# A change to a kernel

A Trainium2 kernel in raw Bass. Each change is traced through the code before it is run; then its result is given, and at the end why.

## The inputs

From the reference program:

~~~python
kernel_name = 'mk_adj_preln_d1_adj_768_d8fa71'
_drawn_inputs = setup_inputs
def setup_inputs(seed: int = 0):
    np.random.seed(seed)
    _w = jnp.asarray
    def _rec_inputs():
        import jax
        import jax.numpy as jnp
        _gk = jax.random.key(seed)
        x = -0.0004039 + 1 * jax.random.normal(jax.random.fold_in(_gk, 1), (128, 64, 768), jnp.float32)
        _w = (1.0 + jnp.arange(64, dtype=jnp.float32)) ** -0.5
        _w = _w / _w.mean()
        _pij = jnp.clip(0.125 * _w[:, None] * _w[None, :], 0.0, 1.0)
        _a = jax.random.uniform(jax.random.fold_in(_gk, 2), (128, 64, 64)) < _pij
        _af = _a.astype(jnp.float32)
        adj = _af
        return x, adj
    x, adj = _rec_inputs()
    def _L0_gnn_setup():
        import jax, jax.numpy as jnp
        import numpy as np
        B, S, H, L = (32, 512, 768, 2)
        def _layer_norm(z, a, b, eps=0.001):
            mu = jnp.mean(z, axis=-1, keepdims=True)
            sigma = jnp.std(z, axis=-1, keepdims=True, ddof=1)
            return (z - mu) / (sigma + eps) * a + b
        key = jax.random.key(seed)
        ks = jax.random.split(key, 6)
        hidden_state = jax.random.normal(ks[0], (B, S, H), dtype=jnp.float32)
        adjacency_matrix = (jax.random.uniform(ks[1], (B, S, S)) < 0.2).astype(jnp.float32)
        W_left = 0.05 * jax.random.normal(ks[2], (L, H, H), dtype=jnp.float32)
        W_right = 0.05 * jax.random.normal(ks[3], (L, H, H), dtype=jnp.float32)
        W_lin = 0.05 * jax.random.normal(ks[4], (L, H, H), dtype=jnp.float32)
        b_lin = jnp.zeros((L, H), dtype=jnp.float32)
        ln_a = jnp.ones((L, H), dtype=jnp.float32)
        ln_b = jnp.zeros((L, H), dtype=jnp.float32)
        return {'hidden_state': hidden_state, 'adjacency_matrix': adjacency_matrix, 'W_left': W_left, 'W_right': W_right, 'W_lin': W_lin, 'b_lin': b_lin, 'ln_a': ln_a, 'ln_b': ln_b}
    _L0_gnn_all = _L0_gnn_setup()
    _L0_gnn_in = {k: v for k, v in _L0_gnn_all.items() if k in ('W_left', 'W_right', 'W_lin', 'b_lin', 'ln_a', 'ln_b', )}
    del _L0_gnn_all
    return {
        "x": x,
        "adj": adj,
        "L0_gnn_W_left": _L0_gnn_in["W_left"],
        "L0_gnn_W_right": _L0_gnn_in["W_right"],
        "L0_gnn_W_lin": _L0_gnn_in["W_lin"],
        "L0_gnn_b_lin": _L0_gnn_in["b_lin"],
        "L0_gnn_ln_a": _L0_gnn_in["ln_a"],
        "L0_gnn_ln_b": _L0_gnn_in["ln_b"],
    }
def setup_inputs(seed=0):
    import zlib
    import numpy as np
    out = dict(_drawn_inputs(seed))
    spreads = {'L0_gnn_b_lin': (0.0, 0.1), 'L0_gnn_ln_a': (1.0, 0.2), 'L0_gnn_ln_b': (0.0, 0.1)}
    factors = {}
    for name, (base, spread) in spreads.items():
        noise = np.random.default_rng([zlib.crc32(name.encode()), seed]).standard_normal(out[name].shape)
        drawn = base * np.exp(spread * noise) if base else spread * noise
        out[name] = jnp.asarray(drawn.astype(out[name].dtype))
    for name, factor in factors.items():
        out[name] = (out[name] * factor).astype(out[name].dtype)
    return out
~~~

## The kernel

This version passes the check below. Parts that the changes do not touch are left out, as marked.

~~~python
from contextlib import ExitStack
import concourse.bass as bass
from concourse import mybir
P = 128
F32 = mybir.dt.float32
F16 = mybir.dt.float16
ALU = mybir.AluOpType
ACT = mybir.ActivationFunctionType
W_SCALE = 2.0 ** 6
ATT_SCALE = 2.0 ** 11
LN_X_EPS = 1e-5
LN_EPS = 1e-3
DEN_EPS = 1e-10
def wait(eng, sem, count):
    if isinstance(count, int) and count <= 0:
        return
    eng.wait_ge(sem, count)
def build(nc, x, adj, adjt, wt, b_lin, ln_a, ln_b, out):
    GRAPHS, S, _ = adj.shape
    H = x.shape[1]
    K = H // P
    HALF = H // 2
    PAIRS = 4
    ROWS = PAIRS * P
    GG = 2 * PAIRS
    NGROUP = GRAPHS // GG
    ITER = NGROUP // 2
    TEMPER_INV = 1.0 / float(H) ** 0.5
    STD_FIX = (H / (H - 1.0)) ** 0.5
    MB = 2 * K
    VH = 2 * PAIRS
    X_STEP = 7
    WCH = 6 * K
    WSLOT = 4
    with ExitStack() as ctx:
        def sb(name, shape, dt=F32):
            return ctx.enter_context(nc.sbuf_tensor(name, shape, dt))
        def sem(name):
            return ctx.enter_context(nc.semaphore(name))
        w_hi = [sb(f"w_hi{m}", [P, K, H], F16) for m in range(6)]
        w_lo = [sb(f"w_lo{m}", [P, K, H], F16) for m in range(6)]
        ht_hi = [sb(f"ht_hi{i}", [P, K, ROWS], F16) for i in range(2)]
        ht_lo = [sb(f"ht_lo{i}", [P, K, ROWS], F16) for i in range(2)]
# ... lines 44 to 49 left out
        norm_rows = [sb(f"norm_rows{i}", [P, H]) for i in range(2)]
        res_rows = [sb(f"res_rows{i}", [P, H]) for i in range(2)]
        x_in = [sb(f"x_in{i}", [P, H]) for i in range(2)]
        h_hi = [sb(f"h_hi{i}", [P, H], F16) for i in range(2)]
        h_lo = [sb(f"h_lo{i}", [P, H], F16) for i in range(2)]
# ... lines 55 to 70 left out
        x_var = sb("x_var", [P, PAIRS])
        x_scale = sb("x_scale", [P, PAIRS])
        x_bias = sb("x_bias", [P, PAIRS])
        c_bn = sb("c_bn", [P, PAIRS, 2, 6])
        c_mv = sb("c_mv", [P, PAIRS, 2])
        c_sd = sb("c_sd", [P, PAIRS])
        c_den = sb("c_den", [P, PAIRS])
        c_scale = sb("c_scale", [P, PAIRS])
        carrier = sb("carrier", [P, 1])
        c_bias = sb("c_bias", [P, PAIRS])
        w_stage = [t[:] for t in (res_rows[0], res_rows[1], norm_rows[0], norm_rows[1])]
        for t in (v_hi, v_lo):
            halves = t[:].rearrange("p a h -> p (a h)").bitcast(F32)
            w_stage += [halves[:, 0:H], halves[:, H:2 * H]]
        x_stage = []
        for t in (ht_hi[1], ht_lo[1]):
            halves = t[:].rearrange("p a h -> p (a h)").bitcast(F32)
            x_stage += [halves[:, 0:H], halves[:, H:2 * H]]
        ps_w = [ctx.enter_context(nc.psum_tensor(f"ps_w{i}", [P, 512], F32)) for i in range(4)]
        ps_s = ctx.enter_context(nc.psum_tensor("ps_s", [P, GG, S], F32))
        ps_s_flat = ps_s[:].rearrange("p g r -> p (g r)")
        ps_x = ctx.enter_context(nc.psum_tensor("ps_x", [P, 512], F32))
        ps_c = [ctx.enter_context(nc.psum_tensor(f"ps_c{i}", [P, 512], F32)) for i in range(2)]
# ... lines 94 to 110 left out
        s_x_bias = sem("x_bias_done")
        s_x_norm = sem("x_norm_done")
# ... lines 113 to 137 left out
        s_c_scale = sem("c_scale_done")
        s_c_bias = sem("c_bias_done")
        s_norm = sem("norm_done")
        s_na = sem("norm_times_a_done")
        s_nb = sem("norm_plus_b_done")
        s_h_hi = sem("h_hi_done")
        s_h_lo = sem("h_lo_done")
        s_final = sem("final_done")
        s_ht = [sem(f"ht_in{i}") for i in range(2)]
        s_carrier = sem("sync_carrier")
        def all_units(eng, unit):
            unit(0, 0)
            with eng.Fori(0, ITER - 1) as i:
                unit(1, i)
                unit(2, i)
                unit(3, i)
                unit(0, i + 1)
            unit(1, ITER - 1)
            unit(2, ITER - 1)
            unit(3, ITER - 1)
        def has_context(pos, it):
            return not (pos == 0 and isinstance(it, int) and it == 0)
        def transposes(pos):
            return pos in (1, 2)
        def finals(pos, it):
            return pos in (0, 3) and has_context(pos, it)
        def is_last(pos, it):
            return pos == 3 and isinstance(it, int) and it == ITER - 1
        def last_banks(p):
            return (ps_c[0], ps_c[1]) if p % 2 == 0 else (ps_s_flat, ps_x)
        def final_group(pos, it):
            return 2 * it if pos == 3 else 2 * it - 1
        def prepares(pos, it):
            return pos == 0 or (pos == 3 and not (isinstance(it, int) and it == ITER - 1))
        def prepared_group(pos, it):
            return 2 * it + 1 if pos == 0 else 2 * it + 2
        w_slot = [c % (2 * WSLOT) if c < 4 * WSLOT else c % WSLOT for c in range(WCH)]
        w_before = [max([b for b in range(c) if w_slot[b] == w_slot[c]], default=-1) for c in range(WCH)]
        w_turn = [1 if c < WSLOT else w_slot[WSLOT:c + 1].count(w_slot[c]) for c in range(WCH)]
        w_in = s_w_first + [s_w[w_slot[c]] for c in range(WSLOT, WCH)]
        def load_weights(eng, c):
            wait(eng, s_w_lo, w_before[c] + 1)
            m, k = c // K, c % K
            eng.dma_start(w_stage[w_slot[c]], wt[m, k * P:(k + 1) * P, :]).then_inc(w_in[c], 16)
        def first_unit_chunks(step):
            before = lambda i: 2 * K + i + min(max(i - 4, 0), 4)
            return list(range(before(step), before(step + 1))) if 0 <= step < MB + VH else []
        assert sum(len(first_unit_chunks(i)) for i in range(MB + VH)) == WCH - 2 * K
        FIRST_ORDER = [(0, 0), (1, 0)]
        for o in range(K - 2):
            FIRST_ORDER += [(o, 1), (o + 2, 0)]
        FIRST_ORDER += [(K - 2, 1), (K - 1, 1)]
        def m_block(first, j):
            if not first:
                return j // 2, j % 2, ps_w[j % 4], j + 1
            o, side = FIRST_ORDER[j]
            return o, side, (ps_w + ps_c)[o] if side == 0 else ps_w[o % 2], K * side + o + 1
        def m_read(first, o, side):
            return FIRST_ORDER.index((o, side)) + 1 if first else 2 * o + side + 1
        block = ctx.enter_context(nc.Block())
        @block.sync
        def _(sp):
            def load_x(g, n, q):
                wait(sp, s_h_lo, PAIRS * (n + 1) + max(q - 1, 0))
                sp.dma_start(x_in[q % 2][:], x[bass.ds(g * ROWS + q * P, P), :]).then_inc(s_x_in[q % 2], 16)
            def load_res(G, p):
                wait(sp, s_out[p % 2], 32 * G + 16 * (p // 2))
                sp.dma_start(res_rows[p % 2][:], x[bass.ds(G * ROWS + p * P, P), :]).then_inc(s_res_in[p % 2], 16)
            def store(G, p):
                wait(sp, s_final, PAIRS * G + p + 1)
                sp.dma_start(out[bass.ds(G * ROWS + p * P, P), :], res_rows[p % 2][:]).then_inc(s_out[p % 2], 16)
            def transpose(u, p):
                for src, dst in ((h_hi, ht_hi), (h_lo, ht_lo)):
                    sp.dma_start_transpose(dst[u % 2][:, :, p * P:(p + 1) * P], src[p % 2][:]
                                           ).then_inc(s_ht[p % 2], 16)
            def transpose_next(pos, it, p):
                n = 4 * it + pos
                sp.wait_ge(s_h_lo, PAIRS * (n + 1) + p + 1)
                sp.sem_inc(s_carrier, 1)
                if p == 0 and has_context(pos, it):
                    sp.wait_ge(s_v, VH * n)
                    sp.sem_inc(s_carrier, 1)
                transpose(pos + 1, p)
            def load_adj(pos, it):
                n = 4 * it + pos
                g = 2 * it + pos % 2
                wait(sp, s_um, n)
                sp.dma_start(mask[0:S, :, :], adjt[bass.ds(g * GG, GG), :, :].rearrange("g j i -> j g i")
                             ).then_inc(s_adj_in, 16)
                sp.dma_start(mask[S:P, :, :], adj[bass.ds(g * GG, GG), :, :].rearrange("g j i -> j g i")
                             ).then_inc(s_adj_in, 16)
                wait(sp, s_e, 2 * n)
                of_pair = adjt[bass.ds(g * GG, GG), :, :].rearrange("(p s) j i -> s j p i", s=2)
                for s in range(2):
                    sp.dma_start(adj_e[s * S:(s + 1) * S, :, :], of_pair[s]).then_inc(s_adje_in, 16)
            def unit(pos, it):
                load_adj(pos, it)
                fin, pre = finals(pos, it), prepares(pos, it)
                G, g = final_group(pos, it), prepared_group(pos, it)
                n = 4 * it + pos
                if transposes(pos):
                    for p in range(PAIRS):
                        transpose_next(pos, it, p)
                if pre:
                    load_x(g, n, 0)
                    load_x(g, n, 1)
                if fin:
                    if pos == 3:
                        wait(sp, s_w_lo, WCH)
                    load_res(G, 0)
                    load_res(G, 1)
                    store(G, 0)
                    load_res(G, 2)
                    store(G, 1)
                    load_res(G, 3)
                    store(G, 2)
                    store(G, 3)
                if pre:
                    for p in range(PAIRS):
                        transpose_next(pos, it, p)
                        if p + 2 < PAIRS:
                            load_x(g, n, p + 2)
            for q in range(PAIRS):
                sp.dma_start(x_stage[q], x[q * P:(q + 1) * P, :]).then_inc(s_x0_in[q], 16)
                if q % 2 == 1:
                    for c in range(q - 1, q + 1):
                        load_weights(sp, c)
            for p in range(PAIRS):
                sp.wait_ge(s_h_lo, p + 1)
                transpose(0, p)
            for l in range(2):
                sp.dma_start(b_lin_bc[l][:], b_lin[l:l + 1, :].broadcast_to([P, H])).then_inc(s_const, 16)
                sp.dma_start(a_bc[l][:], ln_a[l:l + 1, :].broadcast_to([P, H])).then_inc(s_const, 16)
                sp.dma_start(b_bc[l][:], ln_b[l:l + 1, :].broadcast_to([P, H])).then_inc(s_const, 16)
            all_units(sp, unit)
            G = NGROUP - 1
            load_res(G, 0)
            load_res(G, 1)
            for p in range(PAIRS):
# ... lines 277 to 279 left out
            for i in range(2):
                wait(sp, s_out[i], 32 * NGROUP)
        @block.gpsimd
        def _(pool):
            steps = [0]
            def finish(ins):
                steps[0] += 1
                ins.then_inc(s_setup, 1)
                pool.wait_ge(s_setup, steps[0])
            finish(nc.gpsimd.memset(half_pow[:], 0.5))
            finish(nc.gpsimd.memset(neg_half_pow[:], -0.5))
            finish(nc.gpsimd.memset(tri[:], 1.0))
            finish(nc.gpsimd.affine_select(out=tri[0:S, :], in_=tri[0:S, :], compare_op=ALU.is_ge, fill=0.0,
                                           base=0, pattern=[[-1, S]], channel_multiplier=1))
            finish(nc.gpsimd.affine_select(out=tri[S:P, :], in_=tri[S:P, :], compare_op=ALU.is_gt, fill=0.0,
                                           base=0, pattern=[[1, S]], channel_multiplier=-1))
            finish(nc.gpsimd.memset(block_ones[:], 0.0))
            finish(nc.gpsimd.memset(block_ones[0:S, 0:S], 1.0))
            finish(nc.gpsimd.memset(block_ones[S:P, S:P], 1.0))
            def x_stats(g, q):
                pool.wait_ge(s_x_var, PAIRS * g + q + 1)
                nc.gpsimd.tensor_tensor(x_scale[:, q:q + 1], x_var[:, q:q + 1], neg_half_pow[:], ALU.pow
                                        ).then_inc(s_x_scale, 1)
            def context_stats(c, p):
                pool.wait_ge(s_c_mv, c + 1)
                nc.gpsimd.tensor_tensor(c_sd[:, p:p + 1], c_mv[:, p, 1:2], half_pow[:], ALU.pow).then_inc(s_c_sd, 1)
            prepared = [None] * WCH
            for q in range(PAIRS):
                prepared[first_unit_chunks(X_STEP + 2 * q)[0] + WSLOT - 1] = q
            def unit(pos, it):
                n = 4 * it + pos
                pool.wait_ge(s_adj_in, 32 * n + 32)
                nc.gpsimd.tensor_tensor(mask[:], mask[:], tri[:].unsqueeze(1).broadcast_to([P, GG, S]),
                                        ALU.mult).then_inc(s_mask, 1)
                if not has_context(pos, it):
                    for c in range(2 * K, WCH):
                        load_weights(pool, c)
                        if prepared[c] is not None:
                            x_stats(prepared_group(pos, it), prepared[c])
                    return
                for p in range(PAIRS):
                    context_stats(4 * (n - 1) + p, p)
                if prepares(pos, it):
                    for q in range(PAIRS):
                        x_stats(prepared_group(pos, it), q)
            for q in range(PAIRS):
                x_stats(0, q)
            for c in range(WSLOT, 2 * K):
                load_weights(pool, c)
            all_units(pool, unit)
            for p in range(PAIRS):
                context_stats(4 * (4 * ITER - 1) + p, p)
        @block.scalar
        def _(act):
            def split_weights(c):
                m, k = c // K, c % K
                act.wait_ge(w_in[c], 16 * w_turn[c])
                nc.scalar.activation(w_hi[m][:, k, :], w_stage[w_slot[c]], ACT.Copy, scale=W_SCALE
                                     ).then_inc(s_w_hi, 1)
            def x_norm(g, q):
                rows = x_stage[q] if isinstance(g, int) and g == 0 else x_in[q % 2][:]
                act.wait_ge(s_x_bias, PAIRS * g + q + 1)
                nc.scalar.activation(rows, rows, ACT.Relu, scale=x_scale[:, q:q + 1], bias=x_bias[:, q:q + 1]
                                     ).then_inc(s_x_norm, 1)
                return rows
            def h_hi_part(rows, u, p):
                wait(act, s_ht[p % 2], 32 * (2 * u + p // 2))
                nc.scalar.activation(h_hi[p % 2][:], rows, ACT.Relu).then_inc(s_h_hi, 1)
            def x_hi(g, u, q):
                rows = x_norm(g, q)
                act.wait_ge(s_x_norm, PAIRS * g + q + 1)
                h_hi_part(rows, u, q)
            def norm(c, p, slot_wait, banks=ps_c):
                if p >= 2:
                    act.wait_ge(*slot_wait)
                act.wait_ge(s_c_bias, c + 1)
                for i in range(2):
                    ins = nc.scalar.activation(norm_rows[p % 2][:, i * HALF:(i + 1) * HALF], banks[i][:, 0:HALF],
                                               ACT.Identity, scale=c_scale[:, p:p + 1], bias=c_bias[:, p:p + 1])
                ins.then_inc(s_norm, 1)
            def last_norm(p):
                norm(4 * (4 * ITER - 1) + p, p, (s_final, PAIRS * (NGROUP - 1) + p - 1), last_banks(p))
            def prepare(pos, it, step):
                q = (step - X_STEP) // 2
                if prepares(pos, it) and 0 <= q < PAIRS and (step - X_STEP) % 2 == 1:
                    x_hi(prepared_group(pos, it), 4 * it + pos + 1, q)
            def unit(pos, it):
                n = 4 * it + pos
                first = isinstance(it, int) and n == 0
                for j in range(MB):
                    o, side, bank, ended = m_block(first, j)
                    act.wait_ge(s_m, MB * n + ended)
                    if side == 0:
                        wait(act, s_s, K * n + o - 1)
                    nc.scalar.activation(mt_hi[o % 2][:, :, side, :],
                                         bank[:].rearrange("f (g r) -> f g r", r=S), ACT.Copy,
                                         scale=1.0 / W_SCALE).then_inc(s_m_hi, 1)
                    if transposes(pos) and j in (3, 5, 7, 9):
                        p = (j - 3) // 2
                        act.wait_ge(s_nb, 4 * (n - 1) + p + 1)
                        h_hi_part(norm_rows[p % 2][:], n + 1, p)
                    if has_context(pos, it) and j in (2, 4, 6, 8):
                        if pos == 1:
                            act.wait_ge(s_w_lo, WCH)
                        p = j // 2 - 1
                        norm(4 * (n - 1) + p, p,
                             (s_final, PAIRS * final_group(pos, it) + p - 1) if finals(pos, it) else
                             (s_h_lo, PAIRS * (n + 1) + p - 1))
                    prepare(pos, it, j)
                    if first:
                        for c in first_unit_chunks(j):
                            split_weights(c)
                for h in range(VH):
                    act.wait_ge(s_v_sum, VH * n + h + 1)
                    if h == 0:
                        wait(act, s_av, 4 * n)
                    nc.scalar.activation(v_hi[:, h // 2, (h % 2) * HALF:(h % 2 + 1) * HALF], v_sum[h % 2][:],
                                         ACT.Copy).then_inc(s_v_hi, 1)
                    if h == 0:
                        act.wait_ge(s_um, n + 1)
                        nc.scalar.copy(u_shift[0:S, :, :], um[S:P, 0::2, :]).then_inc(s_shift, 1)
                        nc.scalar.copy(u_shift[S:P, :, :], um[0:S, 1::2, :]).then_inc(s_shift, 1)
                        act.wait_ge(s_u, 2 * n + 2)
                        nc.scalar.activation(e_t[:], u_shift[:], ACT.Exp, scale=TEMPER_INV).then_inc(s_exp, 1)
                    prepare(pos, it, MB + h)
                    if first:
                        for c in first_unit_chunks(MB + h):
                            split_weights(c)
                    if is_last(pos, it) and h == VH - 1:
                        last_norm(0)
            x_hi(0, 0, 0)
            split_weights(0)
            x_hi(0, 0, 1)
            split_weights(1)
            x_hi(0, 0, 2)
            split_weights(2)
            x_hi(0, 0, 3)
            split_weights(3)
            for c in range(4, 2 * K):
                split_weights(c)
            act.wait_ge(s_const, 6 * 16)
            all_units(act, unit)
            for p in range(1, PAIRS):
                last_norm(p)
        @block.vector
        def _(dve):
            def carry_wait():
                nc.vector.memset(carrier[:], 0.0)
            def split_weights(c):
                m, k = c // K, c % K
                dve.wait_ge(s_w_hi, c + 1)
                nc.vector.scalar_tensor_tensor(w_lo[m][:, k, :], w_stage[w_slot[c]], W_SCALE, w_hi[m][:, k, :],
                                               ALU.mult, ALU.subtract).then_inc(s_w_lo, 1)
            def x_row_stats(g, q):
                if isinstance(g, int) and g == 0:
                    rows = x_stage[q]
                    dve.wait_ge(s_x0_in[q], 16)
                else:
                    rows = x_in[q % 2][:]
                    dve.wait_ge(s_x_in[q % 2], 32 * g + 16 * (q // 2) - 16)
                for i in range(2):
                    nc.vector.bn_stats(x_bn[:, q, i, :], rows[:, i * HALF:(i + 1) * HALF]).then_inc(s_x_bn, 1)
                dve.wait_ge(s_x_bn, 8 * g + 2 * q + 2)
                carry_wait()
                nc.vector.bn_aggr(x_mv[:, q, :], x_bn[:, q, :, :].rearrange("p a b -> p (a b)")).then_inc(s_x_mv, 1)
                dve.wait_ge(s_x_mv, PAIRS * g + q + 1)
                nc.vector.tensor_scalar(x_var[:, q:q + 1], x_mv[:, q, 1:2], LN_X_EPS, None, ALU.add
                                        ).then_inc(s_x_var, 1)
            def x_shift(g, q):
                dve.wait_ge(s_x_scale, PAIRS * g + q + 1)
                nc.vector.scalar_tensor_tensor(x_bias[:, q:q + 1], x_mv[:, q, 0:1], -1.0, x_scale[:, q:q + 1],
                                               ALU.mult, ALU.mult).then_inc(s_x_bias, 1)
            def h_lo_part(rows, u, p):
                dve.wait_ge(s_h_hi, PAIRS * u + p + 1)
                nc.vector.scalar_tensor_tensor(h_lo[p % 2][:], rows, 0.0, h_hi[p % 2][:],
                                               ALU.max, ALU.subtract).then_inc(s_h_lo, 1)
            def context_stats(c, p, banks=ps_c):
                dve.wait_ge(s_av, c + 1)
                for i in range(2):
                    nc.vector.bn_stats(c_bn[:, p, i, :], banks[i][:, 0:HALF]).then_inc(s_c_bn, 1)
                dve.wait_ge(s_c_bn, 2 * c + 2)
                carry_wait()
                nc.vector.bn_aggr(c_mv[:, p, :], c_bn[:, p, :, :].rearrange("p a b -> p (a b)")).then_inc(s_c_mv, 1)
            def context_scale(c, p):
                dve.wait_ge(s_c_sd, c + 1)
                nc.vector.tensor_scalar(c_den[:, p:p + 1], c_sd[:, p:p + 1], STD_FIX, LN_EPS * ATT_SCALE,
                                        ALU.mult, ALU.add).then_inc(s_c_den, 1)
                dve.wait_ge(s_c_den, c + 1)
                nc.vector.reciprocal(c_scale[:, p:p + 1], c_den[:, p:p + 1]).then_inc(s_c_scale, 1)
                dve.wait_ge(s_c_scale, c + 1)
                nc.vector.scalar_tensor_tensor(c_bias[:, p:p + 1], c_mv[:, p, 0:1], -1.0, c_scale[:, p:p + 1],
                                               ALU.mult, ALU.mult).then_inc(s_c_bias, 1)
            def affine(c, p, layer):
                rows = norm_rows[p % 2]
                dve.wait_ge(s_norm, c + 1)
                nc.vector.tensor_tensor(rows[:], rows[:], a_bc[layer][:], ALU.mult).then_inc(s_na, 1)
                dve.wait_ge(s_na, c + 1)
                nc.vector.tensor_tensor(rows[:], rows[:], b_bc[layer][:], ALU.add).then_inc(s_nb, 1)
            def final(c, G, p):
                affine(c, p, 1)
                res = res_rows[p % 2]
                dve.wait_ge(s_nb, c + 1)
                dve.wait_ge(s_res_in[p % 2], 32 * G + 16 * (p // 2) + 16)
                nc.vector.scalar_tensor_tensor(res[:], norm_rows[p % 2][:], 0.0, res[:], ALU.max, ALU.add
                                               ).then_inc(s_final, 1)
            def v_lo_part(n, h):
                dve.wait_ge(s_v_hi, VH * n + h + 1)
                at = slice((h % 2) * HALF, (h % 2 + 1) * HALF)
                nc.vector.tensor_tensor(v_lo[:, h // 2, at], v_sum[h % 2][:], v_hi[:, h // 2, at], ALU.subtract
                                        ).then_inc(s_v_lo, 1)
            LAST = 4 * (4 * ITER - 1)
            def last_stats(p):
                context_stats(LAST + p, p, last_banks(p))
                context_scale(LAST + p, p)
            def prepare(pos, it, step):
                q, odd = divmod(step - X_STEP, 2)
                if prepares(pos, it):
                    if 1 <= q <= PAIRS and not odd:
                        h_lo_part(x_in[(q - 1) % 2][:], 4 * it + pos + 1, q - 1)
                    if 0 <= q < PAIRS:
                        (x_shift if odd else x_row_stats)(prepared_group(pos, it), q)
            def unit(pos, it):
                n = 4 * it + pos
                layer = pos // 2
                first = isinstance(it, int) and n == 0
                for j in range(MB):
                    o, side, bank, _ = m_block(first, j)
                    dve.wait_ge(s_m_hi, MB * n + j + 1)
                    nc.vector.scalar_tensor_tensor(mt_lo[o % 2][:, :, side, :],
                                                   bank[:].rearrange("f (g r) -> f g r", r=S),
                                                   1.0 / W_SCALE,
                                                   mt_hi[o % 2][:, :, side, :], ALU.mult, ALU.subtract
                                                   ).then_inc(s_m_lo, 1)
                    if has_context(pos, it) and j in (2, 4, 6, 8):
                        context_scale(4 * (n - 1) + j // 2 - 1, j // 2 - 1)
                    if has_context(pos, it) and j in (1, 3, 5, 7):
                        context_stats(4 * (n - 1) + j // 2, j // 2)
                    if transposes(pos) and j in (3, 5, 7, 9):
                        affine(4 * (n - 1) + (j - 3) // 2, (j - 3) // 2, 0)
                    if transposes(pos) and j in (4, 6, 8, 10):
                        p = (j - 4) // 2
                        h_lo_part(norm_rows[p % 2][:], n + 1, p)
                    if finals(pos, it) and j in (3, 5, 7, 9):
                        p = (j - 3) // 2
                        final(4 * (n - 1) + p, final_group(pos, it), p)
                    prepare(pos, it, j)
                    if first:
                        for c in first_unit_chunks(j - 1):
                            split_weights(c)
                for h in range(VH):
                    if h >= 1:
# ... lines 531 to 535 left out
                    if h == 0:
                        dve.wait_ge(s_s, K * n + K)
                        dve.wait_ge(s_mask, n + 1)
                        nc.vector.tensor_tensor(um[:], ps_s[:], mask[:], ALU.mult).then_inc(s_um, 1)
                        for s in range(2):
                            at = slice(s * S, (s + 1) * S)
# ... lines 542 to 544 left out
                    if h == 1:
                        dve.wait_ge(s_exp, n + 1)
                        dve.wait_ge(s_adje_in, 32 * n + 32)
                        nc.vector.tensor_tensor(e_t[:], e_t[:], adj_e[:], ALU.mult).then_inc(s_e, 2)
                    if h == 4:
                        dve.wait_ge(s_den, n + 1)
                        nc.vector.tensor_scalar(den[:], ps_x[:, 0:PAIRS * S].rearrange("p (a b) -> p a b", b=S),
                                                DEN_EPS, None, ALU.add).then_inc(s_den_rd, 1)
                        dve.wait_ge(s_den_rd, n + 1)
                        nc.vector.reciprocal(den[:], den[:]).then_inc(s_recip, 1)
                        dve.wait_ge(s_recip, n + 1)
                        nc.vector.scalar_tensor_tensor(e_t[:], e_t[:], ATT_SCALE, den[:], ALU.mult, ALU.mult
                                                       ).then_inc(s_att, 1)
                        dve.wait_ge(s_att, n + 1)
                        for s in range(2):
                            at = slice(s * S, (s + 1) * S)
                            nc.vector.tensor_copy(att_hi[at, :, at], e_t[at, :, :]).then_inc(s_att_hi, 1)
                        for s in range(2):
                            at = slice(s * S, (s + 1) * S)
                            dve.wait_ge(s_att_hi, 2 * n + 1 + s)
                            nc.vector.tensor_tensor(att_lo[at, :, at], e_t[at, :, :], att_hi[at, :, at],
                                                    ALU.subtract).then_inc(s_att_lo, 1)
                    prepare(pos, it, MB + h)
                    if first:
# ... lines 569 to 573 left out
                if first:
                    for c in first_unit_chunks(MB + VH - 1):
                        split_weights(c)
            nc.vector.memset(att_hi[:], 0.0).then_inc(s_clear, 1)
            nc.vector.memset(att_lo[:], 0.0).then_inc(s_clear, 1)
            dve.wait_ge(s_clear, 2)
            x_row_stats(0, 0)
            x_row_stats(0, 1)
            x_shift(0, 0)
            x_shift(0, 1)
            x_row_stats(0, 2)
            h_lo_part(x_stage[0], 0, 0)
            x_shift(0, 2)
            split_weights(0)
            x_row_stats(0, 3)
            h_lo_part(x_stage[1], 0, 1)
            x_shift(0, 3)
            split_weights(1)
            h_lo_part(x_stage[2], 0, 2)
            split_weights(2)
            h_lo_part(x_stage[3], 0, 3)
            split_weights(3)
            for c in range(4, 2 * K):
                split_weights(c)
            dve.wait_ge(s_const, 6 * 16)
            all_units(dve, unit)
            for p in range(1, PAIRS):
                last_stats(p)
                final(LAST + p - 1, NGROUP - 1, p - 1)
            final(LAST + PAIRS - 1, NGROUP - 1, PAIRS - 1)
        @block.tensor
        def _(pe):
            def three_passes(ps, pieces, sem, weights_moving=False):
                last = len(pieces) - 1
                for i, (st_hi, st_lo, mv_hi, mv_lo) in enumerate(pieces):
                    nc.tensor.matmul(ps, st_hi, mv_hi, start=(i == 0), stop=False)
                    nc.tensor.matmul(ps, st_hi, mv_lo, start=False, stop=False)
                    ins = nc.tensor.matmul(ps, st_lo, mv_hi, start=False, stop=(i == last))
                if sem is not None:
                    ins.then_inc(sem, 1)
            def scores(n, buf, o, first):
                pe.wait_ge(s_m_lo, MB * n + m_read(first, o, 1))
                if o == 0:
                    wait(pe, s_um, n)
                for q in range(GG):
                    at = slice(q * S, (q + 1) * S)
# ... lines 620 to 626 left out
            def context_of(p, banks):
                for i in range(2):
                    at = slice(i * HALF, (i + 1) * HALF)
                    three_passes(banks[i][:, 0:HALF],
                                 [(att_hi[:, p, :], att_lo[:, p, :], v_hi[:, p, at], v_lo[:, p, at])],
                                 s_av if i == 1 else None)
            def context(c, p, n):
                if p == 0:
                    pe.wait_ge(s_att_lo, 2 * n)
                    pe.wait_ge(s_v_lo, VH * n)
                wait(pe, s_norm, c)
                context_of(p, ps_c)
            def last_context(p):
                n = 4 * ITER - 1
                if p == 0:
                    pe.wait_ge(s_att_lo, 2 * n + 2)
                pe.wait_ge(s_v_lo, VH * n + 2 * (p + 1))
                pe.wait_ge(s_norm, PAIRS * n + max(p - 1, 0))
                context_of(p, last_banks(p))
            def unit(pos, it):
                n = 4 * it + pos
                buf = pos % 2
                layer = pos // 2
                first = isinstance(it, int) and n == 0
                hh, hl = ht_hi[buf], ht_lo[buf]
                if first:
                    for p in range(PAIRS):
                        pe.wait_ge(s_ht[p % 2], 32 * (p // 2 + 1))
                        at = slice(p * P, (p + 1) * P)
                        for k in range(K):
                            pe.wait_ge(s_w_lo, k + 1)
                            for o in range(K):
                                of = slice(o * P, (o + 1) * P)
                                bank = (ps_w + ps_c)[o][:, at]
                                nc.tensor.matmul(bank, w_hi[0][:, k, of], hh[:, k, at],
                                                 start=(p == 0 and k == 0), stop=False, skip_group_check=True)
                                nc.tensor.matmul(bank, w_hi[0][:, k, of], hl[:, k, at], start=False, stop=False,
                                                 skip_group_check=True)
                                ins = nc.tensor.matmul(bank, w_lo[0][:, k, of], hh[:, k, at], start=False,
                                                       stop=(k == K - 1), skip_group_check=True)
                                if p == PAIRS - 1 and k == K - 1:
                                    ins.then_inc(s_m, 1)
                    pe.wait_ge(s_w_lo, 2 * K)
                else:
                    for i in range(2):
                        pe.wait_ge(s_ht[i], 64 * (n + 1))
                    if layer == 1:
                        pe.wait_ge(s_w_lo, WCH)
                for j in range(MB):
                    o, side = j // 2, j % 2
                    m = 3 * layer + side
                    bank = ps_w[o % 2] if first else ps_w[j % 4]
                    if first:
                        if side == 0:
                            continue
                        pe.wait_ge(s_m_lo, m_read(True, o, 0) if o < 2 else m_read(True, o - 2, 1))
                    elif j < 4:
                        wait(pe, s_v_sum, VH * n - 3 + j)
                    else:
                        pe.wait_ge(s_m_lo, MB * n + j - 3)
                    three_passes(bank[:],
                                 [(w_hi[m][:, k, o * P:(o + 1) * P], w_lo[m][:, k, o * P:(o + 1) * P],
# ... lines 689 to 693 left out
                if first:
                    pe.wait_ge(s_w_lo, 3 * K)
                for h in range(VH):
                    if h < 4:
                        pe.wait_ge(s_m_lo, MB if first else MB * n + MB - 3 + h)
                    else:
                        pe.wait_ge(s_v_sum, VH * n + h - 3)
                    m = 3 * layer + 2
                    rows = slice(h // 2 * P, (h // 2 + 1) * P)
# ... lines 703 to 708 left out
                    if h == 3:
                        pe.wait_ge(s_e, 2 * n + 2)
                        wait(pe, s_den_rd, n)
                        nc.tensor.matmul(ps_x[:, 0:PAIRS * S], block_ones[:], e_t[:].rearrange("p a b -> p (a b)"),
                                         start=True, stop=True).then_inc(s_den, 1)
                    if is_last(pos, it) and h >= VH - 2:
                        last_context(h - 6)
            pe.wait_ge(s_setup, 8)
            pe.wait_ge(s_clear, 2)
            all_units(pe, unit)
            last_context(2)
            last_context(3)
def kernel(**inputs):
# ... lines 722 to 726 left out
    B, S, H = x.shape
    rows = np.ascontiguousarray(x.reshape(B * S, H))
# ... lines 729 to 740 left out
    aps = [nc.dram_tensor(n, a.shape, mybir.dt.from_np(a.dtype), kind="ExternalInput").ap() for n, a in arrays.items()]
    out = nc.dram_tensor("out", (B * S, H), F32, kind="ExternalOutput").ap()
# ... lines 743 to 746 left out
~~~

## The check

Each version is built for the chip and then run in the instruction-level simulator with its race detector on. The run must end, and the outputs must be finite and agree with the reference within bounds. A version can fail by a data race, a semaphore race, a deadlock, NaN or inf, wrong values, a read of memory that it has not written, or a refusal by the build. The simulator fills memory that was never written with NaN and refuses most reads of bytes that still belong to an earlier tile.

## Change 1, to the kernel above

~~~diff
--- before.py
+++ after.py
@@ -78,6 +78,10 @@
         c_scale = sb("c_scale", [P, PAIRS])
         carrier = sb("carrier", [P, 1])
         c_bias = sb("c_bias", [P, PAIRS])
+        first_h = [(h_hi[i][:], h_lo[i][:]) for i in range(2)]
+        for t in x_in:
+            halves = t[:].bitcast(F16)
+            first_h.append((halves[:, 0:H], halves[:, H:2 * H]))
         w_stage = [t[:] for t in (res_rows[0], res_rows[1], norm_rows[0], norm_rows[1])]
         for t in (v_hi, v_lo):
             halves = t[:].rearrange("p a h -> p (a h)").bitcast(F32)
@@ -144,6 +148,7 @@
         s_h_lo = sem("h_lo_done")
         s_final = sem("final_done")
         s_ht = [sem(f"ht_in{i}") for i in range(2)]
+        s_ht_first = [sem(f"ht_first_in{p}") for p in range(PAIRS)]
         s_carrier = sem("sync_carrier")
         def all_units(eng, unit):
             unit(0, 0)
@@ -198,7 +203,10 @@
         @block.sync
         def _(sp):
             def load_x(g, n, q):
-                wait(sp, s_h_lo, PAIRS * (n + 1) + max(q - 1, 0))
+                if isinstance(n, int) and n == 0 and q < 2:
+                    sp.wait_ge(s_ht_first[q + 2], 32)
+                else:
+                    sp.wait_ge(s_h_lo, PAIRS * (n + 1) + max(q - 1, 0))
                 sp.dma_start(x_in[q % 2][:], x[bass.ds(g * ROWS + q * P, P), :]).then_inc(s_x_in[q % 2], 16)
             def load_res(G, p):
                 wait(sp, s_out[p % 2], 32 * G + 16 * (p // 2))
@@ -206,18 +214,16 @@
             def store(G, p):
                 wait(sp, s_final, PAIRS * G + p + 1)
                 sp.dma_start(out[bass.ds(G * ROWS + p * P, P), :], res_rows[p % 2][:]).then_inc(s_out[p % 2], 16)
-            def transpose(u, p):
-                for src, dst in ((h_hi, ht_hi), (h_lo, ht_lo)):
-                    sp.dma_start_transpose(dst[u % 2][:, :, p * P:(p + 1) * P], src[p % 2][:]
-                                           ).then_inc(s_ht[p % 2], 16)
-            def transpose_next(pos, it, p):
+            def transpose(pos, it, p):
                 n = 4 * it + pos
                 sp.wait_ge(s_h_lo, PAIRS * (n + 1) + p + 1)
                 sp.sem_inc(s_carrier, 1)
                 if p == 0 and has_context(pos, it):
                     sp.wait_ge(s_v, VH * n)
                     sp.sem_inc(s_carrier, 1)
-                transpose(pos + 1, p)
+                for src, dst in ((h_hi, ht_hi), (h_lo, ht_lo)):
+                    sp.dma_start_transpose(dst[(pos + 1) % 2][:, :, p * P:(p + 1) * P], src[p % 2][:]
+                                           ).then_inc(s_ht[p % 2], 16)
             def load_adj(pos, it):
                 n = 4 * it + pos
                 g = 2 * it + pos % 2
@@ -237,7 +243,7 @@
                 n = 4 * it + pos
                 if transposes(pos):
                     for p in range(PAIRS):
-                        transpose_next(pos, it, p)
+                        transpose(pos, it, p)
                 if pre:
                     load_x(g, n, 0)
                     load_x(g, n, 1)
@@ -254,17 +260,22 @@
                     store(G, 3)
                 if pre:
                     for p in range(PAIRS):
-                        transpose_next(pos, it, p)
+                        transpose(pos, it, p)
                         if p + 2 < PAIRS:
                             load_x(g, n, p + 2)
             for q in range(PAIRS):
                 sp.dma_start(x_stage[q], x[q * P:(q + 1) * P, :]).then_inc(s_x0_in[q], 16)
-                if q % 2 == 1:
-                    for c in range(q - 1, q + 1):
+                if q == 1:
+                    for c in range(2):
                         load_weights(sp, c)
             for p in range(PAIRS):
+                sp.wait_ge(s_h_hi, p + 1)
+                sp.dma_start_transpose(ht_hi[0][:, :, p * P:(p + 1) * P], first_h[p][0]).then_inc(s_ht_first[p], 16)
+                if p == 0:
+                    for c in range(2, WSLOT):
+                        load_weights(sp, c)
                 sp.wait_ge(s_h_lo, p + 1)
-                transpose(0, p)
+                sp.dma_start_transpose(ht_lo[0][:, :, p * P:(p + 1) * P], first_h[p][1]).then_inc(s_ht_first[p], 16)
             for l in range(2):
                 sp.dma_start(b_lin_bc[l][:], b_lin[l:l + 1, :].broadcast_to([P, H])).then_inc(s_const, 16)
                 sp.dma_start(a_bc[l][:], ln_a[l:l + 1, :].broadcast_to([P, H])).then_inc(s_const, 16)
@@ -324,7 +335,9 @@
                         x_stats(prepared_group(pos, it), q)
             for q in range(PAIRS):
                 x_stats(0, q)
-            for c in range(WSLOT, 2 * K):
+                if q >= 2:
+                    load_weights(pool, WSLOT + q - 2)
+            for c in range(WSLOT + 2, 2 * K):
                 load_weights(pool, c)
             all_units(pool, unit)
             for p in range(PAIRS):
@@ -336,19 +349,19 @@
                 act.wait_ge(w_in[c], 16 * w_turn[c])
                 nc.scalar.activation(w_hi[m][:, k, :], w_stage[w_slot[c]], ACT.Copy, scale=W_SCALE
                                      ).then_inc(s_w_hi, 1)
-            def x_norm(g, q):
-                rows = x_stage[q] if isinstance(g, int) and g == 0 else x_in[q % 2][:]
+            def h_hi_part(rows, u, p):
+                act.wait_ge(s_ht[p % 2], 32 * (2 * (u - 1) + p // 2))
+                nc.scalar.activation(h_hi[p % 2][:], rows, ACT.Relu).then_inc(s_h_hi, 1)
+            def x_norm(g, u, q):
+                first = isinstance(g, int) and g == 0
+                rows, high = (x_stage[q], first_h[q][0]) if first else (x_in[q % 2][:], h_hi[q % 2][:])
+                scale, bias = x_scale[:, q:q + 1], x_bias[:, q:q + 1]
+                if not first:
+                    wait(act, s_ht[q % 2], 32 * (2 * (u - 1) + q // 2))
                 act.wait_ge(s_x_bias, PAIRS * g + q + 1)
-                nc.scalar.activation(rows, rows, ACT.Relu, scale=x_scale[:, q:q + 1], bias=x_bias[:, q:q + 1]
-                                     ).then_inc(s_x_norm, 1)
-                return rows
-            def h_hi_part(rows, u, p):
-                wait(act, s_ht[p % 2], 32 * (2 * u + p // 2))
-                nc.scalar.activation(h_hi[p % 2][:], rows, ACT.Relu).then_inc(s_h_hi, 1)
-            def x_hi(g, u, q):
-                rows = x_norm(g, q)
-                act.wait_ge(s_x_norm, PAIRS * g + q + 1)
-                h_hi_part(rows, u, q)
+                nc.scalar.activation(high, rows, ACT.Relu, scale=scale, bias=bias).then_inc(s_h_hi, 1)
+                act.wait_ge(s_h_hi, PAIRS * u + q + 1)
+                nc.scalar.activation(rows, rows, ACT.Relu, scale=scale, bias=bias).then_inc(s_x_norm, 1)
             def norm(c, p, slot_wait, banks=ps_c):
                 if p >= 2:
                     act.wait_ge(*slot_wait)
@@ -362,7 +375,7 @@
             def prepare(pos, it, step):
                 q = (step - X_STEP) // 2
                 if prepares(pos, it) and 0 <= q < PAIRS and (step - X_STEP) % 2 == 1:
-                    x_hi(prepared_group(pos, it), 4 * it + pos + 1, q)
+                    x_norm(prepared_group(pos, it), 4 * it + pos + 1, q)
             def unit(pos, it):
                 n = 4 * it + pos
                 first = isinstance(it, int) and n == 0
@@ -407,13 +420,13 @@
                             split_weights(c)
                     if is_last(pos, it) and h == VH - 1:
                         last_norm(0)
-            x_hi(0, 0, 0)
+            x_norm(0, 0, 0)
+            x_norm(0, 0, 1)
             split_weights(0)
-            x_hi(0, 0, 1)
             split_weights(1)
-            x_hi(0, 0, 2)
+            x_norm(0, 0, 2)
             split_weights(2)
-            x_hi(0, 0, 3)
+            x_norm(0, 0, 3)
             split_weights(3)
             for c in range(4, 2 * K):
                 split_weights(c)
@@ -449,10 +462,15 @@
                 dve.wait_ge(s_x_scale, PAIRS * g + q + 1)
                 nc.vector.scalar_tensor_tensor(x_bias[:, q:q + 1], x_mv[:, q, 0:1], -1.0, x_scale[:, q:q + 1],
                                                ALU.mult, ALU.mult).then_inc(s_x_bias, 1)
-            def h_lo_part(rows, u, p):
+            def h_lo_part(u, p):
                 dve.wait_ge(s_h_hi, PAIRS * u + p + 1)
-                nc.vector.scalar_tensor_tensor(h_lo[p % 2][:], rows, 0.0, h_hi[p % 2][:],
+                nc.vector.scalar_tensor_tensor(h_lo[p % 2][:], norm_rows[p % 2][:], 0.0, h_hi[p % 2][:],
                                                ALU.max, ALU.subtract).then_inc(s_h_lo, 1)
+            def x_lo(g, q):
+                rows, (high, low) = ((x_stage[q], first_h[q]) if isinstance(g, int) and g == 0 else
+                                     (x_in[q % 2][:], (h_hi[q % 2][:], h_lo[q % 2][:])))
+                dve.wait_ge(s_x_norm, PAIRS * g + q + 1)
+                nc.vector.tensor_tensor(low, rows, high, ALU.subtract).then_inc(s_h_lo, 1)
             def context_stats(c, p, banks=ps_c):
                 dve.wait_ge(s_av, c + 1)
                 for i in range(2):
@@ -495,7 +513,7 @@
                 q, odd = divmod(step - X_STEP, 2)
                 if prepares(pos, it):
                     if 1 <= q <= PAIRS and not odd:
-                        h_lo_part(x_in[(q - 1) % 2][:], 4 * it + pos + 1, q - 1)
+                        x_lo(prepared_group(pos, it), q - 1)
                     if 0 <= q < PAIRS:
                         (x_shift if odd else x_row_stats)(prepared_group(pos, it), q)
             def unit(pos, it):
@@ -518,7 +536,7 @@
                         affine(4 * (n - 1) + (j - 3) // 2, (j - 3) // 2, 0)
                     if transposes(pos) and j in (4, 6, 8, 10):
                         p = (j - 4) // 2
-                        h_lo_part(norm_rows[p % 2][:], n + 1, p)
+                        h_lo_part(n + 1, p)
                     if finals(pos, it) and j in (3, 5, 7, 9):
                         p = (j - 3) // 2
                         final(4 * (n - 1) + p, final_group(pos, it), p)
@@ -581,17 +599,17 @@
             x_row_stats(0, 1)
             x_shift(0, 0)
             x_shift(0, 1)
+            x_lo(0, 0)
             x_row_stats(0, 2)
-            h_lo_part(x_stage[0], 0, 0)
+            x_lo(0, 1)
             x_shift(0, 2)
             split_weights(0)
             x_row_stats(0, 3)
-            h_lo_part(x_stage[1], 0, 1)
             x_shift(0, 3)
             split_weights(1)
-            h_lo_part(x_stage[2], 0, 2)
+            x_lo(0, 2)
             split_weights(2)
-            h_lo_part(x_stage[3], 0, 3)
+            x_lo(0, 3)
             split_weights(3)
             for c in range(4, 2 * K):
                 split_weights(c)
@@ -651,7 +669,7 @@
                 hh, hl = ht_hi[buf], ht_lo[buf]
                 if first:
                     for p in range(PAIRS):
-                        pe.wait_ge(s_ht[p % 2], 32 * (p // 2 + 1))
+                        pe.wait_ge(s_ht_first[p], 32)
                         at = slice(p * P, (p + 1) * P)
                         for k in range(K):
                             pe.wait_ge(s_w_lo, k + 1)
@@ -669,7 +687,7 @@
                     pe.wait_ge(s_w_lo, 2 * K)
                 else:
                     for i in range(2):
-                        pe.wait_ge(s_ht[i], 64 * (n + 1))
+                        pe.wait_ge(s_ht[i], 64 * n)
                     if layer == 1:
                         pe.wait_ge(s_w_lo, WCH)
                 for j in range(MB):
~~~

### Trace

1. Hunks in order.
- `first_h`: `h_hi/h_lo[0..1]`, then F16 halves of `x_in[0]`, `x_in[1]`.
- `s_ht_first`: four new semaphores.
- `load_x`: at n=0, q<2 it waits on `s_ht_first[q+2]`.
- `transpose_next` is folded into `transpose`.
- SP prologue: weights 2 and 3 move after the first high transpose; each high transpose waits only for `s_h_hi`.
- Pool prologue: chunks 4 and 5 move between the `x_stats` calls.
- ACT: `x_norm` writes the high part first, then the rows; `s_ht` counts use u-1.
- DVE: new `x_lo`, `h_lo_part(u, p)`, new prologue order.
- PE: `s_ht_first[p]` for unit 0, `64 * n` later.

2. Operands. `x_in` is [P, 768] F32, 3072 bytes per partition. Its F16 view has 1536 elements, so the halves start at bytes 0 and 1536. 1536 is a multiple of 32, the dtype is 2-byte, there are 128 partitions and the destination is SBUF, issued from SP. This meets the Trainium skill's DMA transpose constraints (page "DMA: Bandwidth & Descriptors"). `x_lo` has two SBUF inputs, both starting at partition 0, so the quadrants match. No SBUF tensor is added.

3. Who writes `first_h` before it is read? `x_norm(0, 0, q)` writes `first_h[q][0]` and increments `s_h_hi` to q+1. SP waits `s_h_hi, p + 1` before the high transpose. `x_lo(0, q)` writes `first_h[q][1]` and raises `s_h_lo` to q+1; SP waits for that before the low transpose. For q=2 the bytes are `x_in[0]`, for q=3 `x_in[1]`, and no load has touched either yet.

4. Can `load_x` overwrite those halves too early? For q=0 the target is `x_in[0]`, and the wait is `s_ht_first[2] >= 32`. That semaphore gets exactly two increments of 16, so 32 means both transposes have landed and have read their source. SP had also waited `s_h_lo >= 3`, so DVE's read of the high half is finished. q=1 is the same with index 3 and `s_h_lo >= 4`. For q=2 the count is 4+1=5, reached when `x_lo` of group 1, q=0, is finished with `x_in[0]`; q=3 needs 6. At n=3, q=0 the count is 16, long after unit 1's `x_lo` calls. These close.

5. Does the early high transpose touch live data? Its destination is `ht_hi[0]`. The concurrent in-place ACT write goes to `x_stage[q]`, which lies in `ht_hi[1]` or `ht_lo[1]`. Different tensors. The transposes for u=1 write index 1 and wait `s_h_lo >= 5`, after all four `x_lo(0, q)` reads of `x_stage`.

6. Suspicion: at u=1, q=0, `x_norm` waits for `32 * (2 * 0 + 0) = 0`, which `wait` drops. The transposes that read `h_hi[0]` now count on `s_ht_first[0]`, so does anything hold ACT back? The load of `x_in[0]` waits for `s_ht_first[2]`, not for `s_ht_first[0]`. The call, though, is in `prepare` at step 8 of unit(0,0). At j=0 ACT has already executed `act.wait_ge(s_m, MB * n + ended)` with a count of at least 1. The first `s_m` increment requires `p == PAIRS - 1 and k == K - 1`, and PE passed `pe.wait_ge(s_ht_first[p], 32)` for p=0..3 before it. So all eight transposes are complete, DVE's `x_lo` reads included through `s_h_lo`. The same chain covers `h_hi[1]`. For `h_lo[0]`, DVE waits for `s_x_norm`, which follows ACT's wait. Ordered.

7. Later trips of `s_ht`. Each u>=1 adds 64 to each of two semaphores. u=1, q=2: count 32, meaning p=0's two transposes. u=2, p=0: 64, all of u=1 on that slot. u=3, p=3: 32*(4+1)=160 on slot 1, that is 128 plus p=1's 32. PE at n needs u=1..n, hence `64 * n`; n=1 gives 64, and n=4*ITER-1 gives the final total. Can a later DMA fill in for an earlier one? The transposes of p+2 need `s_h_lo` for p+2, whose high part waited for the slot's full earlier count, so they are never in flight together on one semaphore.

8. High and rows in `x_norm`. The high activation increments `s_h_hi`; ACT waits `PAIRS * u + q + 1` before the in-place one, so the write of `rows` follows the read. g=0,u=0: counts 1..4. Group 1 is u=1: 5..8. Group 2 is u=4: 17..20, after units 1 and 2 added u=2 and u=3. `s_x_norm` counts 4g+q+1. `x_lo` waits for it, which also covers the completed high part. Values: low = relu(affine) - high, equal to the former `max(rows,0) - high` because rows are already nonnegative.

9. `x_scale` and `x_bias` reuse: the next group's `x_row_stats` and `x_shift` run on DVE after `x_lo(g, q)` has waited for `s_x_norm`. Pool writes the scale only after `s_x_var`. Both ACT readers are finished by then.

10. Prologue deadlock. DVE: stats 0, 1, shift 0, 1, `x_lo` 0, stats 2, `x_lo` 1, shift 2, split 0, stats 3, shift 3, split 1, `x_lo` 2, split 2, `x_lo` 3, split 3. ACT: norm 0, 1, split 0, 1, norm 2, split 2, norm 3, split 3. `x_lo` 0 and 1 need norms 0 and 1, which need shifts 0 and 1. DVE split 0 needs ACT split 0, fed by chunk 0, which SP loads early. DVE split 1 needs ACT split 1. Norm 2 needs shift 2, which is earlier on DVE. Split 2 needs chunk 2, issued by SP after `s_h_hi >= 1` and before it waits for `s_h_lo`. Norm 3 needs shift 3, also earlier. No cycle.

11. Pool: q=2 loads chunk 4, q=3 chunk 5, then 6..11: each once. Chunks 4..7 have `w_before` -1 and fresh slots 4..7; chunk 8 waits `s_w_lo >= 1`, and DVE's split 0 needs only shift 2, whose `x_stats` precedes it. Chunks 2 and 3 use `norm_rows`, unwritten before. `first_h` does not overlap any `w_stage` buffer.

12. Steady-state deadlock: ACT at q=2 waits for the transposes of p=0, which need `s_h_lo` for p=0 and, with context, `s_v >= VH * n`. The old `h_hi_part` held the equivalent wait in the same call, so only its order against `s_x_bias` changes. That wait comes from DVE's odd-step `x_shift`, which does not depend on ACT's blocked call. The omitted unit lines contain no changed text.

13. Weighing. The riskiest access is ACT's unguarded overwrite of `h_hi[0]` at u=1, closed by `pe.wait_ge(s_ht_first[p], 32)` ahead of `s_m`. The `x_in` alias is closed by `sp.wait_ge(s_ht_first[q + 2], 32)`. A small doubt remains over the transpose from a half-row source. The forecast is a pass.

Verdict before the run: it passes the check (chance of passing: 88 in 100).

### Result

The version passed the check.

## Why change 1 passed

A near version failed with a semaphore race:

~~~text
SemaphoreRace: PE (I-3959) waits for semaphore $168 ht_in0 >= 32, which can be met by SP (I-59) (incremented it to 16), SP (I-63) (incremented it to 32) and also by SP (I-63) (incremented it to 32), SP (I-69) (incremented it to 48): on hardware the wait may pass after either.
~~~

From that version to this one (the hunks that bear on the fault; 3 others are left out):

~~~diff
--- before.py
+++ after.py
@@ -149,4 +149,5 @@
         s_final = sem("final_done")
         s_ht = [sem(f"ht_in{i}") for i in range(2)]
+        s_ht_first = [sem(f"ht_first_in{p}") for p in range(PAIRS)]
         s_carrier = sem("sync_carrier")
         def all_units(eng, unit):
@@ -204,5 +205,5 @@
             def load_x(g, n, q):
                 if isinstance(n, int) and n == 0 and q < 2:
-                    sp.wait_ge(s_ht[q], 64)
+                    sp.wait_ge(s_ht_first[q + 2], 32)
                 else:
                     sp.wait_ge(s_h_lo, PAIRS * (n + 1) + max(q - 1, 0))
@@ -270,10 +271,10 @@
             for p in range(PAIRS):
                 sp.wait_ge(s_h_hi, p + 1)
-                sp.dma_start_transpose(ht_hi[0][:, :, p * P:(p + 1) * P], first_h[p][0]).then_inc(s_ht[p % 2], 16)
+                sp.dma_start_transpose(ht_hi[0][:, :, p * P:(p + 1) * P], first_h[p][0]).then_inc(s_ht_first[p], 16)
                 if p == 0:
                     for c in range(2, WSLOT):
                         load_weights(sp, c)
                 sp.wait_ge(s_h_lo, p + 1)
-                sp.dma_start_transpose(ht_lo[0][:, :, p * P:(p + 1) * P], first_h[p][1]).then_inc(s_ht[p % 2], 16)
+                sp.dma_start_transpose(ht_lo[0][:, :, p * P:(p + 1) * P], first_h[p][1]).then_inc(s_ht_first[p], 16)
             for l in range(2):
                 sp.dma_start(b_lin_bc[l][:], b_lin[l:l + 1, :].broadcast_to([P, H])).then_inc(s_const, 16)
@@ -669,5 +670,5 @@
                 if first:
                     for p in range(PAIRS):
-                        pe.wait_ge(s_ht[p % 2], 32 * (p // 2 + 1))
+                        pe.wait_ge(s_ht_first[p], 32)
                         at = slice(p * P, (p + 1) * P)
                         for k in range(K):
~~~

The weakest place was completion counting in the prologue. A high transpose waits only for `sp.wait_ge(s_h_hi, p + 1)`. For p=2 its source is half of `x_in[0]`, so ACT writes it without waiting for the transposes of p=0. The high transpose of p=2 can therefore be in flight beside both transposes of p=0.

In the near version these share `s_ht[p % 2]`, and PE waits there with `32 * (p // 2 + 1)`, which is 32 for p=0. The message names SP increments to 16, 32 and 48 on `ht_in0`: likely the high p=0, low p=0 and high p=2 transposes. The third can stand in for one of the first two.

The passing version gives each p its own `s_ht_first[p]`, incremented twice by 16. Hence `pe.wait_ge(s_ht_first[p], 32)` and `sp.wait_ge(s_ht_first[q + 2], 32)` need both. Before the change, `h_hi_part` waited for `s_ht[0] >= 32` ahead of high part 2, which kept p=2 out of flight.

The deciding rule is in the message and on the skill's DMA page: completion is not FIFO, and DMAs in flight on one semaphore can fill each other's count.

The trace in hindsight. The forecast was right. Step 4 decided it, with "exactly two increments of 16"; step 6 closed the dropped wait at u=1. Step 7 asked whether a later DMA can fill in for an earlier one, but only for u>=1, so the prologue case was never put as a question.

Step 11, "needs only shift 2", is false: DVE's split 0 also waits `s_w_hi >= 1` and stands behind `x_lo(0, 1)`. Step 12, "only its order against `s_x_bias` changes", is false: the `s_ht` wait now also precedes the in-place row write. Neither makes a cycle. Step 1, "chunks 4 and 5 move between the `x_stats` calls", is false for chunk 5: it is still loaded after `x_stats(0, 3)`, and only chunk 4 moves ahead of that call. This does not touch the verdict.

The pass settles the half-row source doubt for the build and simulator; the chip was not run.

To carry over. When a change removes a wait that kept DMAs apart, recheck each semaphore they share: a partial count identifies them only if no later increment can land before that count is complete.
